# A change to a kernel

A Trainium2 kernel in Tile. Each change is traced through the code before it is run; then its result is given, and at the end why.

## The inputs

From the reference program:

~~~python
kernel_name = 'mk_gnn_resnorm_d1_gnn_r8_718a2d'
~~~

The reference program's inputs, by name, type and shape:

~~~text
x: float32 [6250, 64]
src: int32 [206250]
dst: int32 [206250]
edge_attr_64: float32 [206250, 64]
L0_gnn_Wq: float32 [3, 64, 64]
L0_gnn_bq: float32 [3, 64]
L0_gnn_Wk: float32 [3, 64, 64]
L0_gnn_bk: float32 [3, 64]
L0_gnn_Wv: float32 [3, 64, 64]
L0_gnn_bv: float32 [3, 64]
L0_gnn_We: float32 [3, 64, 64]
L0_gnn_Ws: float32 [3, 64, 64]
L0_gnn_bs: float32 [3, 64]
L0_gnn_ln_gamma: float32 [2, 64]
L0_gnn_ln_beta: float32 [2, 64]
~~~

## The kernel

This version passes the check below. Parts that the changes do not touch are left out, as marked.

~~~python
from contextlib import ExitStack
import concourse.bass as bass
import concourse.tile as tile
from concourse import mybir
from concourse.bass import ds
from concourse.masks import make_identity
from concourse._compat import with_exitstack
F32 = mybir.dt.float32
I32 = mybir.dt.int32
BF16 = mybir.dt.bfloat16
AF = mybir.ActivationFunctionType
ALU = mybir.AluOpType
AX = mybir.AxisListType
ENG = mybir.EngineType
P = 128
D = 64
L = 3
T = 4
CH = T * P
BIG = 1.0e30
M_INIT = -1.0e20
NONE = 1.0e6
EPS = 1e-5
W = 32
BITS = 5
FAR = 2.0**100
GS = 4
LB = 4
FB = 6
KB = 8
PICKS = (1, 2)
LEAD = 4
@with_exitstack
def general_path(
    ctx: ExitStack,
    tc: tile.TileContext,
    x: bass.AP,
# ... lines 38 to 52 left out
):
    nc = tc.nc
    N = out.shape[0]
    NB = x.shape[0] // P
    NC = dst.shape[0]
    GS = 4
    groups = [(g, min(GS, NB - g)) for g in range(0, NB, GS)]
    J = -(-NC * NB // P)
    const = ctx.enter_context(tc.tile_pool(name="const", bufs=1))
    dram = ctx.enter_context(tc.tile_pool(name="dram", bufs=1, space=bass.MemoryType.DRAM))
    state = ctx.enter_context(tc.tile_pool(name="state", bufs=1))
    psum = ctx.enter_context(tc.tile_pool(name="psum", bufs=2, space=bass.MemoryType.PSUM))
    def ps(tag):
        return psum.tile([P, 512], F32, tag=tag, name=f"ps_{tag}")
    ident = const.tile([P, P], F32, name="ident")
    make_identity(nc, ident)
    wcat = const.tile([D, L, 3 * D], F32, name="wcat")
    bcat = const.tile([P, L, 3 * D], F32, name="bcat")
# ... lines 71 to 74 left out
    wq = const.tile([D, L, D], F32, name="wq")
    nc.sync.dma_start(wq, Wq.rearrange("l i o -> i l o"))
    bqT = const.tile([D, L], F32, name="bqT")
    with nc.allow_non_contiguous_dma(reason="three columns"):
        nc.scalar.dma_start(bqT, bq.rearrange("l o -> o l"))
    we = const.tile([D, L, D], F32, name="we")
    nc.sync.dma_start(we, We.rearrange("l i o -> i l o"))
    ev = const.tile([P, L, D], F32, name="ev")
    nc.sync.dma_start(ev[D:P], We.rearrange("l i o -> i l o"))
    eq = const.tile([D, L, P], F32, name="eq")
    pw = ps("a")
    for i in range(L):
        nc.vector.tensor_copy(ev[:D, i, :], ident[:D, :D])
# ... lines 88 to 90 left out
    gb = const.tile([P, L - 1, 2, D], F32, name="gb")
    nc.scalar.dma_start(gb[:, :, 0, :], gamma.partition_broadcast(P))
    nc.scalar.dma_start(gb[:, :, 1, :], beta.partition_broadcast(P))
    eps = const.tile([P, 1], F32, name="eps")
    nc.vector.memset(eps, EPS)
    src_sb = const.tile([P, NC * T], I32, name="src_sb")
    nc.scalar.dma_start(src_sb, src)
    y = state.tile([P, NB, D], F32, name="y")
    nc.sync.dma_start(y, x.rearrange("(b p) d -> p b d", p=P))
    sk = state.tile([P, NB, D], F32, name="sk")
    qq = state.tile([P, NB * P], F32, name="qq")
    acc = state.tile([P, NB * P], F32, name="acc")
    meta = state.tile([P, NB, 3], F32, name="meta")
    pairs = dram.tile([P * J, 2], I32, name="pairs")
    n_pairs = const.tile([1, 1], I32, name="n_pairs")
    with tc.tile_pool(name="plan", bufs=1) as plan:
        NK = -(-NC // P)
        rows = plan.tile([P, NK, CH], I32, name="rows")
        first = plan.tile([P, NK], F32, name="first")
        last = plan.tile([P, NK], F32, name="last")
        nc.vector.memset(first, NONE)
        nc.vector.memset(last, -1.0)
        for k in range(NK):
            n = min(P, NC - k * P)
            nc.sync.dma_start(rows[:n, k, :], dst[k * P : k * P + n, :])
            nc.vector.tensor_reduce(first[:n, k : k + 1], rows[:n, k, :], AX.X, ALU.min)
            nc.vector.tensor_reduce(last[:n, k : k + 1], rows[:n, k, :], AX.X, ALU.max)
        nc.vector.tensor_scalar(first, first, -float(P), None, ALU.add)
        base = plan.tile([P, NB], F32, name="base")
        nc.gpsimd.iota(base, pattern=[[P, NB]], base=0, channel_multiplier=0, allow_small_or_imprecise_dtypes=True)
        chunk = plan.tile([P, NK], F32, name="chunk")
        nc.gpsimd.iota(chunk, pattern=[[P, NK]], base=0, channel_multiplier=1, allow_small_or_imprecise_dtypes=True)
        c_lo = plan.tile([P, NK], F32, name="c_lo")
        nc.vector.tensor_scalar(c_lo, chunk, -NONE, None, ALU.add)
        c_hi = plan.tile([P, NK], F32, name="c_hi")
        nc.vector.tensor_scalar(c_hi, chunk, 1.0, None, ALU.add)
        p_lo, p_hi = ps("a"), ps("s")
        for k in range(NK):
            has = plan.tile([P, NB], F32, tag="has", bufs=2, name="has")
            nc.vector.tensor_scalar(has, base, first[:, k : k + 1], None, ALU.is_gt)
            nc.vector.scalar_tensor_tensor(has, base, last[:, k : k + 1], has, ALU.is_le, ALU.mult)
            for col, p in ((c_lo, p_lo), (c_hi, p_hi)):
                m = plan.tile([P, NB], F32, tag="m", bufs=4, name="m")
                nc.vector.tensor_scalar(m, has, col[:, k : k + 1], None, ALU.mult)
                nc.tensor.transpose(p[:NB, k * P : (k + 1) * P], m, ident)
        span = plan.tile([NB, 3], F32, name="span")
        nc.vector.tensor_reduce(span[:, 0:1], p_lo[:NB, : NK * P], AX.X, ALU.min)
        nc.vector.tensor_scalar(span[:, 0:1], span[:, 0:1], NONE, None, ALU.add)
        nc.vector.tensor_reduce(span[:, 1:2], p_hi[:NB, : NK * P], AX.X, ALU.max)
        nc.vector.tensor_tensor(span[:, 2:3], span[:, 1:2], span[:, 0:1], ALU.subtract)
        nc.vector.tensor_scalar(span[:, 2:3], span[:, 2:3], 0.0, None, ALU.max)
        ones = plan.tile([NB, P], F32, name="ones")
        nc.vector.memset(ones, 1.0)
        spread = plan.tile([NB, 2, P], F32, name="spread")
        nc.vector.tensor_scalar(spread[:, 0, :], ones, span[:, 0:1], None, ALU.mult)
        nc.vector.tensor_scalar(spread[:, 1, :], ones, span[:, 2:3], None, ALU.mult)
        upto = plan.tile([NB, NB], F32, name="upto")
# ... lines 148 to 150 left out
        )
        p_end, p_first = ps("p"), ps("g")
        nc.tensor.matmul(p_end[:, :NB], spread[:, 1, :], upto, start=True, stop=True)
        nc.tensor.matmul(p_first[:, :NB], spread[:, 0, :], ident[:NB, :NB], start=True, stop=True)
        end = plan.tile([P, NB], F32, name="end")
        nc.vector.tensor_copy(end, p_end[:, :NB])
        shift = plan.tile([P, NB], F32, name="shift")
        nc.vector.tensor_copy(shift, p_first[:, :NB])
        step = plan.tile([P, NB], F32, name="step")
        if NB > 1:
            nc.vector.tensor_tensor(shift[:, 1:], shift[:, 1:], end[:, : NB - 1], ALU.subtract)
            nc.vector.tensor_tensor(step[:, : NB - 1], shift[:, 1:], shift[:, : NB - 1], ALU.subtract)
        pair = plan.tile([P, J], F32, name="pair")
        nc.gpsimd.iota(pair, pattern=[[1, J]], base=0, channel_multiplier=J, allow_small_or_imprecise_dtypes=True)
        of_b = plan.tile([P, J], F32, name="of_b")
        nc.vector.memset(of_b, 0.0)
        of_c = plan.tile([P, J], F32, name="of_c")
        nc.vector.tensor_scalar(of_c, pair, shift[:, 0:1], None, ALU.add)
        for b in range(NB - 1):
            past = plan.tile([P, J], F32, tag="past", bufs=2, name="past")
            nc.vector.tensor_scalar(past, pair, end[:, b : b + 1], None, ALU.is_ge)
            nc.vector.tensor_tensor(of_b, of_b, past, ALU.add)
            nc.vector.scalar_tensor_tensor(of_c, past, step[:, b : b + 1], of_c, ALU.mult, ALU.add)
        both = plan.tile([P, J, 2], I32, name="both")
        nc.vector.tensor_copy(both[:, :, 0], of_b)
# ... lines 176 to 187 left out
    def norm(pool, t, i):
        stat = pool.tile([P, NB], F32, tag="stat", name="stat", bufs=2)
        sq = pool.tile([P, NB, D], F32, tag="sq", name="sq", bufs=1)
        nc.vector.tensor_reduce(stat, t, AX.X, ALU.add)
        nc.vector.tensor_scalar(stat, stat, 1.0 / D, None, ALU.mult)
        nc.vector.tensor_tensor(t, t, stat.unsqueeze(2).to_broadcast([P, NB, D]), ALU.subtract)
        nc.scalar.activation(sq, t, AF.Square)
        var = pool.tile([P, NB], F32, tag="stat", name="var", bufs=2)
        nc.vector.tensor_reduce(var, sq, AX.X, ALU.add)
        nc.scalar.activation(var, var, AF.Sqrt, bias=eps, scale=1.0 / D)
        nc.vector.reciprocal(var, var)
        nc.vector.tensor_tensor(t, t, var.unsqueeze(2).to_broadcast([P, NB, D]), ALU.mult)
        if i is not None:
            for k, op in ((0, ALU.mult), (1, ALU.add)):
                nc.vector.tensor_tensor(t, t, gb[:, i, k : k + 1, :].to_broadcast([P, NB, D]), op)
    for layer in range(L):
        table = dram.tile([NB * P, 2 * D], F32, name=f"table{layer}")
        with tc.tile_pool(name=f"node{layer}", bufs=2) as work:
            for g, n in groups:
# ... lines 207 to 209 left out
                xT = work.tile([D, GS * P], F32, name="xT")
# ... lines 211 to 213 left out
                qT = work.tile([D, GS * P], F32, name="qT")
# ... lines 215 to 218 left out
                kv = work.tile([P, GS, 2 * D], F32, name="kv")
# ... lines 220 to 237 left out
        with tc.tile_pool(name=f"ahead{layer}", bufs=1) as ahead, tc.tile_pool(name=f"edge{layer}", bufs=2) as work:
# ... lines 239 to 246 left out
                feat = pipe.intermediate_tile([P, T, 3 * D], F32, name="feat")
# ... lines 248 to 260 left out
            def attend(pipe, iv, loaded):
# ... lines 262 to 269 left out
                cur = work.tile([P, 3], F32, name="cur", bufs=3)
                nc.vector.tensor_copy(cur, meta[:, ds(b, 1), :])
                q = work.tile([P, P], F32, name="q", bufs=3)
# ... lines 273 to 276 left out
                featT = work.tile([P, CH], F32, name="featT")
# ... lines 278 to 280 left out
                score = work.tile([P, CH], F32, name="score")
                nc.vector.tensor_scalar(score, to, cur[:, 0:1], -BIG, ALU.not_equal, ALU.mult)
                new = work.tile([P, 2], F32, name="new", bufs=3)
# ... lines 284 to 293 left out
                neg = work.tile([P, 1], F32, name="neg", bufs=3)
                nc.vector.tensor_scalar(neg, new[:, 0:1], -1.0, None, ALU.mult)
                keep = work.tile([P, 1], F32, name="keep", bufs=3)
                nc.scalar.activation(keep, cur[:, 1:2], AF.Exp, bias=neg)
                total_p = work.tile([P, 1], F32, name="total_p", bufs=3)
                prob = work.tile([P, CH], F32, name="prob")
# ... lines 300 to 303 left out
                probT = work.tile([P, CH], F32, name="probT")
# ... lines 305 to 317 left out
        with tc.tile_pool(name=f"post{layer}", bufs=2) as work:
            inv = work.tile([P, NB], F32, name="inv", bufs=1)
            nc.vector.tensor_scalar(inv, meta[:, :, 2], 1.0e-30, None, ALU.max)
            nc.vector.reciprocal(inv, inv)
            for g, n in groups:
                w = work.tile([P, GS, P], F32, name="w")
# ... lines 324 to 332 left out
                wT = work.tile([P, GS * P], F32, name="wT")
# ... lines 334 to 348 left out
    with tc.tile_pool(name="end", bufs=1) as work:
        x0 = work.tile([P, NB, D], F32, name="x0")
        nc.sync.dma_start(x0, x.rearrange("(b p) d -> p b d", p=P))
        top = work.tile([P, NB], F32, name="top")
        nc.vector.tensor_reduce(top, y, AX.X, ALU.max)
        nc.vector.tensor_tensor(y, y, top.unsqueeze(2).to_broadcast([P, NB, D]), ALU.subtract)
        ex = work.tile([P, NB, D], F32, name="ex")
        nc.scalar.activation(ex, y, AF.Exp)
        lse = work.tile([P, NB], F32, name="lse")
# ... lines 358 to 387 left out
):
    nc = tc.nc
    N = out.shape[0]
    NB = x.shape[0] // P
    NC = dst.shape[0]
    NK = -(-NC // P)
    R = P + 2
# ... lines 395 to 408 left out
    const = ctx.enter_context(tc.tile_pool(name="const", bufs=1))
    dram = ctx.enter_context(tc.tile_pool(name="dram", bufs=1, space=bass.MemoryType.DRAM))
    state = ctx.enter_context(tc.tile_pool(name="state", bufs=1))
    psum = ctx.enter_context(tc.tile_pool(name="psum", bufs=2, space=bass.MemoryType.PSUM))
    inputs = ctx.enter_context(tc.tile_pool(name="inputs", bufs=2))
    picks = ctx.enter_context(tc.tile_pool(name="picks", bufs=2))
    feats = ctx.enter_context(tc.tile_pool(name="feats", bufs=FB))
    tos = ctx.enter_context(tc.tile_pool(name="tos", bufs=3))
    turns = ctx.enter_context(tc.tile_pool(name="turns", bufs=1))
    ahead = ctx.enter_context(tc.tile_pool(name="ahead", bufs=3))
    work = ctx.enter_context(tc.tile_pool(name="work", bufs=2))
    small = ctx.enter_context(tc.tile_pool(name="small", bufs=3))
    nodes = ctx.enter_context(tc.tile_pool(name="nodes", bufs=2))
    def ps(tag):
        return psum.tile([P, 512], F32, tag=tag, name=f"ps_{tag}", bufs={"a": 3, "x": 2}.get(tag, 1))
    xins = [inputs.tile([P, NB, D], F32, name="xin")]
    start = inputs.tile([P, NB, D], F32, name="xin").rearrange("p b d -> p (b d)")
    MOST = max(PICKS)
    def picked(layer, k):
        return PICKS[k % len(PICKS)] if batches[k][1] == LB and (layer or k >= LEAD) else 0
    xts = [x] + [dram.tile([NB * P, D], F32, name=f"x{i}") for i in range(1, L)]
    HEAD = FB * LB * T
    src_a = const.tile([P, HEAD], I32, name="src_a")
    nc.sync.dma_start(src_a, src[:, :HEAD])
    src_b = const.tile([P, NC * T], I32, name="src_b")
    loaded = {}
    def fetch(layer, k):
        c0, m = batches[k]
        feat = feats.tile([P, LB, T, 2 * D], F32, name="feat")
        nc.sync.dma_start(
            feat[:, :m, :, D:].rearrange("p c t d -> p (c t) d"),
            ea[c0 : c0 + m].rearrange("c (t p) d -> p (c t) d", p=P),
        )
        loaded[layer, k] = feat
    def gather(layer, k):
        c0, m = batches[k]
        feat = loaded[layer, k]
        index = src_a if (c0 + m) * T <= HEAD else src_b
        for c in range(m):
            for t in range(T):
                if m == LB and c * T + t >= LB * T - picked(layer, k):
                    continue
                i = (c0 + c) * T + t
                nc.gpsimd.indirect_dma_start(
                    out=feat[:, c, t, :D],
                    out_offset=None,
                    in_=xts[layer][:, :],
                    in_offset=bass.IndirectOffsetOnAxis(ap=index[:, i : i + 1], axis=0),
                )
    ident = const.tile([P, P], F32, name="ident")
    make_identity(nc, ident)
    count = const.tile([P, 1], F32, name="count")
# ... lines 461 to 463 left out
    for k in range(NK):
        n = min(P, NC - k * P)
        nc.sync.dma_start(rows[k][:n, :], dst[k * P : k * P + n, :])
    ke = const.tile([D, 2, L, D], F32, name="ke")
    nc.scalar.dma_start(ke[:, 0], Wk.rearrange("l i o -> i l o"))
    nc.scalar.dma_start(ke[:, 1], We.rearrange("l i o -> i l o"))
    wq = const.tile([D, L, D], F32, name="wq")
    nc.scalar.dma_start(wq, Wq.rearrange("l i o -> i l o"))
    bqT = const.tile([D, L], F32, name="bqT")
    bkT = const.tile([D, L], F32, name="bkT")
# ... lines 474 to 476 left out
    ws = const.tile([D, L, D + 1], F32, name="ws")
    nc.scalar.dma_start(ws[:, :, :D], Ws.rearrange("l i o -> i l o"))
    sb = const.tile([P, L, D + 1], F32, name="sb")
    nc.scalar.dma_start(sb[:, :, :D], bs.partition_broadcast(P))
    def rows_of(g, n):
        y = nodes.tile([P, GS, D], F32, name="xr")[:, :n]
        nc.sync.dma_start(y, x[g * P : (g + n) * P, :].rearrange("(j p) d -> p j d", p=P))
        return y
    def enter(b0, b1):
        nc.sync.dma_start(xins[0][:, b0:b1], x[b0 * P : b1 * P, :].rearrange("(j p) d -> p j d", p=P))
# ... lines 487 to 493 left out
    spans = dram.tile([NK * P, 2], F32, name="spans")
    places = dram.tile([NC, BITS + 1, CH], BF16, name="places")
    base = const.tile([1, NC], I32, name="base")
    ends = turns.tile([1, NC, 2], F32, name="ends")
    span = const.tile([P, NK, 2], F32, name="span")
    tables = [dram.tile([(NB + 1) * P, R], F32, name=f"part{h}") for h in range(2)]
    empty = const.tile([P, R], F32, name="empty")
    qq = dram.tile([P, (NB + 1) * P], F32, name="qq")
    sk = state.tile([P, NB, D + 1], F32, name="sk")
    eps = const.tile([P, 1], F32, name="eps")
    def locate(k):
        n = min(P, NC - k * P)
        place = turns.tile([P, CH], F32, name="place")
        nc.vector.tensor_scalar(place[:n], rows[k][:n], float(N), span[:n, k, 0:1], ALU.min, ALU.subtract)
        bits = turns.tile([P, BITS + 1, CH], BF16, name="bits")
        nc.vector.memset(bits[:, BITS, :], 1.0)
        for b in reversed(range(BITS)):
            nc.vector.tensor_scalar(bits[:n, b, :], place[:n], 2.0**b, None, ALU.is_ge)
            if b:
                nc.vector.scalar_tensor_tensor(place[:n], bits[:n, b, :], -(2.0**b), place[:n], ALU.mult, ALU.add)
            yield
        nc.sync.dma_start(places[k * P : k * P + n], bits[:n])
    own = const.tile([P, 1], F32, name="own")
    nc.vector.tensor_copy(own, count)
    bit = const.tile([P, BITS + 1], F32, name="bit")
    for b in (6, 5) + tuple(reversed(range(BITS))):
        h = bit[:, min(b, BITS) : min(b, BITS) + 1]
        nc.vector.tensor_scalar(h, own, 2.0**b, None, ALU.is_ge)
        nc.vector.scalar_tensor_tensor(own, h, -(2.0**b), own, ALU.mult, ALU.add)
# ... lines 523 to 525 left out
    code = const.tile([P, LB * (BITS + 1)], F32, name="code")
    nc.vector.memset(code, 0.0)
    for j in range(LB):
        nc.vector.tensor_copy(
            code[j * W : (j + 1) * W, j * (BITS + 1) : (j + 1) * (BITS + 1)], bit[j * W : (j + 1) * W, :]
        )
    pc = ps("a")
    nc.tensor.transpose(pc[: LB * (BITS + 1), :P], code, ident)
    codeT = const.tile([LB * (BITS + 1), P], BF16, name="codeT")
    nc.vector.tensor_scalar(codeT, pc[: LB * (BITS + 1), :P], FAR, None, ALU.mult)
    nc.vector.memset(eps, EPS)
    nc.vector.memset(empty, 0.0)
    nc.vector.memset(empty[:, P : P + 1], -M_INIT)
    nc.vector.memset(span, 0.0)
    for k in range(NK):
        n = min(P, NC - k * P)
        nc.vector.tensor_reduce(span[:n, k, 0:1], rows[k][:n, :], AX.X, ALU.min)
        nc.vector.tensor_reduce(span[:n, k, 1:2], rows[k][:n, :], AX.X, ALU.max)
    nc.vector.tensor_scalar(span, span, float(N), None, ALU.min)
    nc.scalar.dma_start(qq[:, NB * P :], empty[:, :P])
    nc.sync.dma_start(spans.rearrange("(k p) two -> p k two", p=P), span)
# ... lines 547 to 549 left out
    eq = const.tile([D, L, P], F32, name="eq")
    def widen(i):
        pw = ps("a")
        for h in range(2):
            nc.tensor.transpose(pw[:D, h * D : (h + 1) * D], ke[:, h, i, :], ident[:D, :D])
        nc.vector.tensor_copy(eq[:, i, :], pw[:D, :P])
        nc.tensor.transpose(pw[:D, P : P + D], wq[:, i, :], ident[:D, :D])
        wqT = turns.tile([D, D], F32, name="wqT")
        nc.vector.tensor_copy(wqT, pw[:D, P : P + D])
        nc.tensor.matmul(pw[:D, P + D : P + D + 1], wqT, bkT[:, i : i + 1], start=True, stop=True)
        nc.tensor.matmul(
            pw[:, P + D + 1 : P + D + 2],
            bqT[:, i : i + 1].to_broadcast([D, P]),
            bkT[:, i : i + 1],
            start=True,
            stop=True,
        )
        nc.vector.tensor_scalar(ws[:, i, D:], pw[:D, P + D : P + D + 1], D**-0.5, None, ALU.mult)
        nc.vector.tensor_scalar(sb[:, i, D:], pw[:, P + D + 1 : P + D + 2], D**-0.5, None, ALU.mult)
    def judge():
        for _ in range(8):
            yield
        first, last = ends[:, :, 0], ends[:, :, 1]
        need = start[0:1, NK * CH : NK * CH + NC]
        nc.vector.memset(need, 0.0)
        for (g, n), c in zip(groups, done):
            if c < NC:
                nc.vector.memset(need[:, c:], float((g + n) * P))
                yield
        have = start[0:1, NK * CH + NC : NK * CH + 2 * NC]
        nc.vector.memset(have, float((GS - 1) * P))
        for k in range(2, len(groups) + 1):
            nodes_ready = (groups[k][0] - 1) * P if k < len(groups) else NB * P
            nc.vector.memset(have[:, 6 + k :], float(nodes_ready))
            yield
        odd = turns.tile([1, 4, NC], BF16, name="odd")
        nc.vector.memset(odd, 0.0)
        nc.vector.tensor_tensor(odd[:, 0, :], last, first, ALU.subtract)
        nc.vector.tensor_scalar(odd[:, 0, :], odd[:, 0, :], float(W), None, ALU.is_ge)
        yield
        if NC > 2:
            nc.vector.tensor_tensor(odd[:, 1, : NC - 2], last[:, : NC - 2], first[:, 2:], ALU.is_ge)
        nc.vector.tensor_tensor(odd[:, 2, :], need, first, ALU.is_gt)
        yield
        nc.vector.tensor_tensor(odd[:, 3, :], first, have, ALU.is_gt)
        worst = turns.tile([1, 1], F32, name="worst")
        nc.vector.tensor_reduce(worst, odd.rearrange("o k c -> o (k c)"), AX.X, ALU.max)
        nc.vector.tensor_copy(irregular, worst)
    ve = const.tile([P, L, D], F32, name="ve")
    bvb = const.tile([P, L, D], F32, name="bvb")
    gb = const.tile([P, L - 1, 2, D], F32, name="gb")
    NT = NC // LB
    NH = -(-NB // KB)
    steps = [P * 2**b for b in range((NB - 1).bit_length())]
    LOW = KB.bit_length() - 1
    assert NT <= P
    keyT = const.tile([NT, MOST * P], F32, name="keyT")
    which = const.tile([P, MOST, NT, KB], BF16, name="which")
    rank = const.tile([P, NH], F32, name="rank")
    nc.gpsimd.iota(rank, pattern=[[P, NH]], base=0, channel_multiplier=1, allow_small_or_imprecise_dtypes=True)
    def keys():
        nc.scalar.dma_start(src_b, src)
        yield
        key = turns.tile([P, MOST, NT], F32, name="key")
        low = turns.tile([P, MOST, NT], F32, name="low")
        h = turns.tile([P, 2, MOST, NT], F32, name="bits_of")
        tiles = src_b[:, : NT * LB * T].rearrange("p (k t) -> p t k", t=LB * T)
        nc.vector.tensor_copy(key, tiles[:, LB * T - MOST :, :])
        nc.vector.memset(low, 0.0)
        for b in reversed(range(len(steps))):
            nc.vector.tensor_scalar(h[:, 0], key, float(steps[b]), None, ALU.is_ge)
            nc.vector.scalar_tensor_tensor(key, h[:, 0], -float(steps[b]), key, ALU.mult, ALU.add)
            if b < LOW:
                nc.vector.scalar_tensor_tensor(low, h[:, 0], 2.0**b, low, ALU.mult, ALU.add)
            elif b == len(steps) - 1:
                nc.vector.tensor_scalar(h[:, 1], h[:, 0], float(steps[b - LOW]), None, ALU.mult)
            else:
                nc.vector.scalar_tensor_tensor(h[:, 1], h[:, 0], float(steps[b - LOW]), h[:, 1], ALU.mult, ALU.add)
            yield
        if len(steps) > LOW:
            nc.vector.tensor_tensor(key, key, h[:, 1], ALU.add)
        for b in range(KB):
            nc.vector.tensor_scalar(which[:, :, :, b], low, float(b), None, ALU.is_equal)
        yield
        pt = ps("p")
        for s in range(MOST):
            nc.tensor.transpose(pt[:NT, s * P : (s + 1) * P], key[:, s, :], ident)
        nc.vector.tensor_copy(keyT, pt[:NT, : MOST * P])
    hots = {}
    def aim(layer, k):
        if k >= len(batches) or not picked(layer, k):
            return
        n = picked(layer, k) * P
        pk = ps("p")[:, :n]
        nc.tensor.matmul(
            pk, ident[:NT, k : k + 1].to_broadcast([NT, P]), keyT[:, MOST * P - n :], start=True, stop=True
        )
        hot = picks.tile([P, NH, MOST * P], F32, name="hot")
        for h in reversed(range(NH)):
            nc.vector.tensor_scalar(hot[:, h, :n], pk, rank[:, h : h + 1], None, ALU.is_equal)
        hots[layer, k] = hot
    def pick(layer, k):
        if k >= len(batches) or not picked(layer, k):
            return
        hot = hots.pop((layer, k))
        n = picked(layer, k)
        for s in range(n):
            px = ps("x").rearrange("p (b d) -> p b d", b=KB)
            for h in range(NH):
                b0, b1 = h * KB, min((h + 1) * KB, NB)
                nc.tensor.matmul(
                    px[:, : b1 - b0, :].rearrange("p b d -> p (b d)"),
# ... lines 662 to 666 left out
                if h == NH // 2:
                    yield
            rows = picks.tile([P, KB, D], F32, name="rows_of_b", bufs=1)
            nc.vector.tensor_tensor(
                rows, px, which[:, MOST - n + s, k, :].unsqueeze(2).to_broadcast([P, KB, D]), ALU.mult
            )
            nc.vector.tensor_reduce(
                loaded[layer, k][:, LB - 1, T - n + s, :D], rows.rearrange("p b d -> p d b"), AX.X, ALU.add
            )
            yield
    def late():
        for g, n in groups + [(NB, 1)]:
            for h in range(2):
                nc.scalar.dma_start(
                    tables[h][g * P : (g + n) * P, :].rearrange("(b p) c -> p b c", p=P),
                    empty.unsqueeze(1).to_broadcast([P, n, R]),
                )
            if g == 0:
# ... lines 685 to 689 left out
            elif g // GS < L:
                widen(g // GS)
            yield
        for k in range(1, NK):
            yield from locate(k)
    def project(layer, g, n, y):
        pt = ps("a")
        for j in range(n):
            nc.tensor.transpose(pt[:D, j * P : (j + 1) * P], y[:, j, :], ident)
        xT = nodes.tile([D, GS * P], F32, name="xT")
        nc.vector.tensor_copy(xT[:, : n * P], pt[:D, : n * P])
        yield
        pq = ps("a")
        nc.tensor.matmul(pq[:D, : n * P], wq[:, layer, :], xT[:, : n * P], start=True, stop=True)
        qT = nodes.tile([D, GS * P], F32, name="qT")
        nc.scalar.activation(qT[:, : n * P], pq[:D, : n * P], AF.Identity, bias=bqT[:, layer : layer + 1])
        pk = ps("g")[:, : n * (D + 1)].rearrange("p (j c) -> p j c", j=n)
        for j in range(n):
            nc.tensor.matmul(pk[:, j, :], xT[:, j * P : (j + 1) * P], ws[:, layer, :], start=True, stop=True)
        pe = ps("p")
        nc.tensor.matmul(pe[:, : n * P], eq[:, layer, :], qT[:, : n * P], start=True, stop=True)
        qs = nodes.tile([P, GS * P], F32, name="qs")
        nc.scalar.activation(qs[:, : n * P], pe[:, : n * P], AF.Copy, scale=D**-0.5)
        nc.sync.dma_start(qq[:, g * P : (g + n) * P], qs[:, : n * P])
        nc.vector.tensor_tensor(
            sk[:, g : g + n, :], pk, sb[:, layer : layer + 1, :].to_broadcast([P, n, D + 1]), ALU.add
        )
    def begin(g, n):
        yield from project(0, g, n, xins[0][:, g : g + n])
    def norm(t, n, i):
        stat = small.tile([P, GS, nc.vector.BN_STATS_DIM], F32, name="stat")
        mv = small.tile([P, GS, nc.vector.BN_AGGR_DIM], F32, name="mv")
        for j in range(n):
            nc.vector.bn_stats(out=stat[:, j, :], in_=t[:, j, :])
        for j in range(n):
            nc.vector.bn_aggr(out=mv[:, j, :], in_=stat[:, j, :])
        dev = small.tile([P, GS], F32, name="dev")[:, :n]
        nc.scalar.activation(dev, mv[:, :n, 1], AF.Sqrt, bias=eps)
        yield
        nc.vector.reciprocal(dev, dev)
        for j in range(n):
            nc.vector.tensor_scalar(
                t[:, j, :], t[:, j, :], mv[:, j, 0:1], dev[:, j : j + 1], ALU.subtract, ALU.mult
            )
        if i is not None:
            for k, op in ((0, ALU.mult), (1, ALU.add)):
                nc.vector.tensor_tensor(t, t, gb[:, i, k : k + 1, :].to_broadcast([P, n, D]), op)
    def finish(layer, g, n):
        at_end = g + n == NB
        both = nodes.tile([P, 2, GS, R], F32, name="both")
        for h in range(2):
            nc.sync.dma_start(
                both[:, h, :n, :], tables[h][g * P : (g + n) * P, :].rearrange("(j p) c -> p j c", p=P)
            )
        xr = rows_of(g, n) if layer == L - 1 else None
        yield
        mm = small.tile([P, 2, GS], F32, name="mm")[:, :, :n]
        qb = sk[:, g : g + n, D].unsqueeze(1).to_broadcast([P, 2, n])
        nc.vector.tensor_tensor(mm, qb, both[:, :, :n, P], ALU.subtract)
        top = small.tile([P, GS], F32, name="top")[:, :n]
        nc.vector.tensor_tensor(top, mm[:, 0], mm[:, 1], ALU.max)
        nc.vector.tensor_tensor(mm, mm, top.unsqueeze(1).to_broadcast([P, 2, n]), ALU.subtract)
        nc.scalar.activation(mm, mm, AF.Exp)
        if at_end and layer < L - 1:
            nc.scalar.preload_act_table(AF.Sqrt)
        yield
        w = nodes.tile([P, 2, GS, P], F32, name="w", bufs=1)
        nc.vector.tensor_tensor(
            w[:, :, :n, :], both[:, :, :n, :P], mm.unsqueeze(3).to_broadcast([P, 2, n, P]), ALU.mult
        )
        nc.vector.tensor_tensor(w[:, 0, :n], w[:, 0, :n], w[:, 1, :n], ALU.add)
        yield
        pt = ps("a")
        for j in range(n):
            nc.tensor.transpose(pt[:, j * P : (j + 1) * P], w[:, 0, j, :], ident)
        wT = nodes.tile([P, GS * P], F32, name="wT")
        nc.scalar.copy(wT[:, : n * P], pt[:, : n * P])
        el = small.tile([P, 2, GS], F32, name="el")[:, :, :n]
        nc.vector.tensor_tensor(el, mm, both[:, :, :n, P + 1], ALU.mult)
        inv = small.tile([P, GS], F32, name="inv")
        has = small.tile([P, GS], F32, name="has")[:, :n]
# ... lines 771 to 774 left out
        vb = nodes.tile([P, GS, D], F32, name="vb")[:, :n]
        nc.vector.tensor_tensor(
            vb,
            bvb[:, layer : layer + 1, :].to_broadcast([P, n, D]),
            has.unsqueeze(2).to_broadcast([P, n, D]),
            ALU.mult,
        )
        nc.vector.tensor_tensor(vb, vb, sk[:, g : g + n, :D], ALU.add)
        yield
        po = ps("g")[:, : n * D].rearrange("p (j d) -> p j d", d=D)
        for j in range(n):
            nc.tensor.matmul(po[:, j, :], wT[:, j * P : (j + 1) * P], ve[:, layer, :], start=True, stop=True)
        if layer < L - 1:
            if g == 0:
                xins.append(inputs.tile([P, NB, D], F32, name="xin"))
            y = xins[layer + 1][:, g : g + n]
        else:
            y = nodes.tile([P, GS, D], F32, name="y")[:, :n]
# ... lines 793 to 797 left out
        if layer < L - 1:
            yield from norm(y, n, layer)
            nc.sync.dma_start(
                xts[layer + 1][g * P : (g + n) * P, :].rearrange("(j p) d -> p j d", p=P), y
            )
            written.add((layer, g))
            yield
            yield from project(layer + 1, g, n, y)
            return
        top = small.tile([P, GS], F32, name="high")[:, :n]
        nc.vector.tensor_reduce(top, y, AX.X, ALU.max)
        nc.vector.tensor_tensor(y, y, top.unsqueeze(2).to_broadcast([P, n, D]), ALU.subtract)
        ex = nodes.tile([P, GS, D], F32, name="ex")[:, :n]
        nc.scalar.activation(ex, y, AF.Exp)
        if at_end:
            nc.scalar.preload_act_table(AF.Ln)
        nc.vector.tensor_tensor(y, y, xr, ALU.add)
        yield
        lse = small.tile([P, GS], F32, name="lse")
        nc.vector.tensor_reduce(lse[:, :n], ex, AX.X, ALU.add)
        nc.scalar.activation(lse[:, :n], lse[:, :n], AF.Ln)
        if at_end:
            nc.scalar.preload_act_table(AF.Sqrt)
        yield
        for j in range(n):
            nc.vector.tensor_scalar(y[:, j, :], y[:, j, :], lse[:, j : j + 1], None, ALU.subtract)
        yield from norm(y, n, None)
        full = min(n, N // P - g)
        if full:
            nc.sync.dma_start(out[g * P : (g + full) * P, :].rearrange("(j p) d -> p j d", p=P), y[:, :full])
        if full < n:
            nc.sync.dma_start(out[(g + full) * P :, :], y[: N - (g + full) * P, full, :])
    active = []
    written = set()
    def advance():
        for g in list(active):
            if next(g, active) is active:
                active.remove(g)
    class Unit:
        def __init__(self, layer, c, m):
            self.layer, self.c, self.m = layer, c, m
            self.b = []
            self.featT = []
            self.q = ahead.tile([P, LB, W], F32, name="q")
            self.to = tos.tile([LB * (BITS + 1), CH], BF16, name="to")
            nc.sync.dma_start(
                self.to[: m * (BITS + 1), :], places[c : c + m].rearrange("c b e -> (c b) e")
            )
        def ask(self, j):
            c = self.c + j
            b = nc.values_load(
                base[0:1, c : c + 1],
                engines=(ENG.SP,),
                min_val=0,
                max_val=NB * P,
                skip_runtime_bounds_check_because="the least of a chunk's nodes, NB*128 at most",
            )
            self.b.append(b)
            nc.sync.dma_start(self.q[:, j, :], qq[:, ds(b, W)])
        def feat(self, j):
            c = self.c + j
            return loaded[self.layer, c // LB][:, c % LB]
        def turn(self, j):
            featT = work.tile([P, CH], F32, name="featT", bufs=LB + 2)
            self.featT.append(featT)
            pt = ps("a")
            for t in range(T):
                nc.tensor.transpose(pt[:, t * P : (t + 1) * P], self.feat(j)[:, t, :], ident)
            nc.scalar.copy(featT, pt)
        def scores(self):
            k, n = self.m * (BITS + 1), self.m * W
            self.p_s = ps("s")
            nc.tensor.matmul(self.p_s[:n], codeT[:k, :n], self.to[:k, :], start=True, stop=False)
            for j in range(self.m):
                nc.tensor.matmul(
                    self.p_s[j * W : (j + 1) * W, :], self.q[:, j, :], self.featT[j], start=False, stop=True
                )
            self.part = work.tile([P, R], F32, name="part", bufs=4)
            top = small.tile([P, 1], F32, name="most")
            nc.vector.tensor_reduce(top[:n], self.p_s[:n], AX.X, ALU.max)
            neg = self.part[:n, P : P + 1]
            nc.vector.tensor_scalar(neg, top[:n], -1.0, -M_INIT, ALU.mult, ALU.min)
            self.prob = work.tile([P, CH], F32, name="prob")
            nc.scalar.activation(
                self.prob[:n], self.p_s[:n], AF.Exp, bias=neg, accum_out=self.part[:n, P + 1 : P + 2]
            )
        def weights(self):
            n = self.m * W
            p_t = ps("p").rearrange("p (t n) -> p t n", t=T)
            for t in range(T):
                nc.tensor.transpose(p_t[:, t, :n], self.prob[:n, t * P : (t + 1) * P], ident[:n, :n])
            self.probT = work.tile([P, T, P], F32, name="probT")
            nc.vector.tensor_copy(self.probT[:, :, :n], p_t[:, :, :n])
        def sums(self):
            p_g = ps("g")
            for t in range(T):
                for j in range(self.m):
                    nc.tensor.matmul(
                        p_g[j * W : (j + 1) * W, :P],
                        self.probT[:, t, j * W : (j + 1) * W],
                        self.feat(j)[:, t, :],
                        start=(t == 0),
                        stop=(t == T - 1),
                    )
            n = self.m * W
            nc.scalar.copy(self.part[:n, :P], p_g[:n, :P])
        def store(self):
            for j, b in enumerate(self.b):
                nc.sync.dma_start(
                    tables[(self.c + j) % 2][ds(b, W), :], self.part[j * W : (j + 1) * W, :]
                )
    widen(0)
    first = begin(*groups[0])
    next(first)
    rest = locate(0)
    next(rest), next(rest)
    next(first, None)
    next(rest), next(rest)
    for _ in first:
        pass
    for _ in rest:
        pass
    nc.vector.tensor_copy(base, ends[:, :, 0])
    active.append(begin(*groups[1]))
    active.append(keys())
    active.append(late())
    active.append(judge())
    advance()
    waiting = [begin(g, n) for g, n in groups[2:]]
    chunks = {}
    NU = len(units)
    CLOSE = NU - 5
    def ask(layer, u):
        if u < NU:
            chunks[layer, u] = Unit(layer, *units[u])
            for j in range(units[u][1]):
                chunks[layer, u].ask(j)
    def room(layer, k):
        if k < len(batches):
            fetch(layer, k)
            gather(layer, k)
        elif layer + 1 < L and k - len(batches) < FB:
            fetch(layer + 1, k - len(batches))
    class Line:
        def __init__(self, layer):
            self.layer = layer
            self.todo = list(zip(done, groups))
            self.scored = self.weighed = self.summed = self.stored = 0
        def sums(self, to):
            for u in range(self.summed, to):
                chunks[self.layer, u].sums()
                if units[u][1] == LB or u == NU - 1:
                    room(self.layer, u + FB if units[u][1] == LB else len(batches) - 1 + FB)
                self.summed = u + 1
        def weights(self, to):
            for u in range(self.weighed, to):
                chunks[self.layer, u].weights()
                self.weighed = u + 1
        def scores(self, to):
            for u in range(self.scored, to):
                chunks[self.layer, u].scores()
                self.scored = u + 1
        def store(self):
            for u in range(self.stored, self.summed):
                chunks[self.layer, u].store()
                self.stored = u + 1
            ended = sum(units[self.stored - 1]) if self.stored else 0
            while self.todo and self.todo[0][0] <= ended:
                active.append(finish(self.layer, *self.todo.pop(0)[1]))
    def step(n=1):
        for _ in range(n):
            if waiting:
                active.append(waiting.pop(0))
            advance()
    ask(0, 0)
    for layer in range(L):
        line = Line(layer)
        if picked(layer, 0):
            assert all((layer - 1, g) in written for g, n in groups)
            aim(layer, 0)
            for _ in pick(layer, 0):
                pass
        aim(layer, 1)
        for u in range(NU - 2):
            close = u >= CLOSE
            this = chunks[layer, u]
            picking = pick(layer, u + 1)
            line.sums(u - 2)
            line.weights(u - 1)
            line.scores(u)
            this.turn(0)
            step(1 + close)
            ask(layer, u + 1)
            next(picking, None)
            aim(layer, u + 2)
            this.turn(1)
            line.store()
            step(1 + close)
            next(picking, None)
            if close:
                line.sums(u - 1)
                line.weights(u)
            this.turn(2)
            line.store()
            step(1 + close)
            next(picking, None)
            next(picking, None)
            if close:
                line.sums(u)
            line.store()
            assert next(picking, None) is None
            this.turn(3)
            step(1 + close)
        ask(layer, NU - 1)
        rest, last = chunks[layer, NU - 2], chunks[layer, NU - 1]
        line.scores(NU - 2)
        if layer + 1 < L:
            ask(layer + 1, 0)
        rest.turn(0)
        line.weights(NU - 2)
        step(2)
        for j in range(1, rest.m):
            rest.turn(j)
        line.sums(NU - 2)
        line.store()
        step(2)
        line.scores(NU - 1)
        line.weights(NU - 1)
        step(2)
        last.turn(0)
        line.scores(NU)
        line.sums(NU - 1)
        line.store()
        line.weights(NU)
        line.sums(NU)
        line.store()
        while active:
            advance()
        if layer + 1 < L:
            assert all((layer, g) in written for g, n in groups)
            for k in range(FB):
                if (layer + 1, k) not in loaded:
                    fetch(layer + 1, k)
                gather(layer + 1, k)
def kernel_body(tc: tile.TileContext, *args):
    nc = tc.nc
    with tc.tile_pool(name="flag", bufs=1) as pool:
        irregular = pool.tile([1, 1], I32, name="irregular")
        with tc.manual_schedule(engines={ENG.PE, ENG.DVE, ENG.Activation, ENG.SP, ENG.Pool}):
            main_path(tc, *args, irregular)
        flag = nc.values_load(irregular[0:1, 0:1], min_val=0, max_val=1, skip_runtime_bounds_check_because="a comparison")
        with tc.If(flag > 0):
            general_path(tc, *args)
_W = ["Wq", "bq", "Wk", "bk", "Wv", "bv", "We", "Ws", "bs", "ln_gamma", "ln_beta"]
def kernel(**inputs):
# ... lines 1053 to 1056 left out
    N, E = x.shape[0], src.shape[0]
    NP, NC = -(-N // P) * P, -(-E // CH)
    EP = NC * CH
# ... lines 1060 to 1071 left out
    args = [nc.dram_tensor(n, a.shape, mybir.dt.from_np(a.dtype), kind="ExternalInput").ap() for n, a in arrays.items()]
    args.append(nc.dram_tensor("out_0", (N, D), F32, kind="ExternalOutput").ap())
# ... lines 1074 to 1078 left out
~~~

## The check

Each version is built for the chip and then run in the instruction-level simulator with its race detector on. The run must end, and the outputs must be finite and agree with the reference within bounds. A version can fail by a data race, a semaphore race, a deadlock, NaN or inf, wrong values, a read of memory that it has not written, or a refusal by the build. The simulator fills memory that was never written with NaN and refuses most reads of bytes that still belong to an earlier tile. Tile gives a tile its slot at its first write; tiles of one tag take their slots in the order in which the code first writes them, while other ready work may be reordered; a deadlock over slots is found when the kernel is built.

## Change 1, to the kernel above

~~~diff
--- before.py
+++ after.py
@@ -28,7 +28,7 @@
 LB = 4
 FB = 6
 KB = 8
-PICKS = (1, 2)
+PICKS = (1,)
 LEAD = 4
 @with_exitstack
 def general_path(
@@ -580,7 +580,7 @@
         nc.vector.memset(have, float((GS - 1) * P))
         for k in range(2, len(groups) + 1):
             nodes_ready = (groups[k][0] - 1) * P if k < len(groups) else NB * P
-            nc.vector.memset(have[:, 6 + k :], float(nodes_ready))
+            nc.vector.memset(have[:, 7 + k :], float(nodes_ready))
             yield
         odd = turns.tile([1, 4, NC], BF16, name="odd")
         nc.vector.memset(odd, 0.0)
@@ -706,6 +706,7 @@
         pk = ps("g")[:, : n * (D + 1)].rearrange("p (j c) -> p j c", j=n)
         for j in range(n):
             nc.tensor.matmul(pk[:, j, :], xT[:, j * P : (j + 1) * P], ws[:, layer, :], start=True, stop=True)
+        yield
         pe = ps("p")
         nc.tensor.matmul(pe[:, : n * P], eq[:, layer, :], qT[:, : n * P], start=True, stop=True)
         qs = nodes.tile([P, GS * P], F32, name="qs")
@@ -828,11 +829,13 @@
         if full < n:
             nc.sync.dma_start(out[(g + full) * P :, :], y[: N - (g + full) * P, full, :])
     active = []
+    ending = []
     written = set()
-    def advance():
-        for g in list(active):
-            if next(g, active) is active:
-                active.remove(g)
+    def advance(those=None):
+        those = active if those is None else those
+        for g in list(those):
+            if next(g, those) is those:
+                those.remove(g)
     class Unit:
         def __init__(self, layer, c, m):
             self.layer, self.c, self.m = layer, c, m
@@ -872,14 +875,14 @@
                 nc.tensor.matmul(
                     self.p_s[j * W : (j + 1) * W, :], self.q[:, j, :], self.featT[j], start=False, stop=True
                 )
-            self.part = work.tile([P, R], F32, name="part", bufs=4)
+            self.part = work.tile([P, 2, R], F32, name="part", bufs=4)
             top = small.tile([P, 1], F32, name="most")
             nc.vector.tensor_reduce(top[:n], self.p_s[:n], AX.X, ALU.max)
-            neg = self.part[:n, P : P + 1]
+            neg = self.part[:n, 0, P : P + 1]
             nc.vector.tensor_scalar(neg, top[:n], -1.0, -M_INIT, ALU.mult, ALU.min)
             self.prob = work.tile([P, CH], F32, name="prob")
             nc.scalar.activation(
-                self.prob[:n], self.p_s[:n], AF.Exp, bias=neg, accum_out=self.part[:n, P + 1 : P + 2]
+                self.prob[:n], self.p_s[:n], AF.Exp, bias=neg, accum_out=self.part[:n, 0, P + 1 : P + 2]
             )
         def weights(self):
             n = self.m * W
@@ -888,23 +891,28 @@
                 nc.tensor.transpose(p_t[:, t, :n], self.prob[:n, t * P : (t + 1) * P], ident[:n, :n])
             self.probT = work.tile([P, T, P], F32, name="probT")
             nc.vector.tensor_copy(self.probT[:, :, :n], p_t[:, :, :n])
+            nc.vector.tensor_copy(self.part[:n, 1, P:], self.part[:n, 0, P:])
         def sums(self):
-            p_g = ps("g")
+            p_g = ps("g")[:, : 2 * P].rearrange("p (h c) -> p h c", h=2)
+            n = self.m * W
+            c = self.c % LB
+            batch = loaded[self.layer, self.c // LB]
             for t in range(T):
-                for j in range(self.m):
+                for j in range(0, self.m, 2):
+                    w = min(2, self.m - j)
                     nc.tensor.matmul(
-                        p_g[j * W : (j + 1) * W, :P],
-                        self.probT[:, t, j * W : (j + 1) * W],
-                        self.feat(j)[:, t, :],
+                        p_g[j * W : (j + w) * W, :w, :],
+                        self.probT[:, t, j * W : (j + w) * W],
+                        batch[:, c + j : c + j + w, t, :],
                         start=(t == 0),
                         stop=(t == T - 1),
                     )
-            n = self.m * W
-            nc.scalar.copy(self.part[:n, :P], p_g[:n, :P])
+            w = min(2, self.m)
+            nc.scalar.copy(self.part[:n, :w, :P], p_g[:n, :w, :])
         def store(self):
             for j, b in enumerate(self.b):
                 nc.sync.dma_start(
-                    tables[(self.c + j) % 2][ds(b, W), :], self.part[j * W : (j + 1) * W, :]
+                    tables[(self.c + j) % 2][ds(b, W), :], self.part[j * W : (j + 1) * W, j % 2, :]
                 )
     widen(0)
     first = begin(*groups[0])
@@ -963,12 +971,16 @@
                 self.stored = u + 1
             ended = sum(units[self.stored - 1]) if self.stored else 0
             while self.todo and self.todo[0][0] <= ended:
-                active.append(finish(self.layer, *self.todo.pop(0)[1]))
+                ending.append(finish(self.layer, *self.todo.pop(0)[1]))
     def step(n=1):
         for _ in range(n):
             if waiting:
                 active.append(waiting.pop(0))
             advance()
+    def close_up(n=1):
+        step(n)
+        for _ in range(n):
+            advance(ending)
     ask(0, 0)
     for layer in range(L):
         line = Line(layer)
@@ -986,20 +998,20 @@
             line.weights(u - 1)
             line.scores(u)
             this.turn(0)
-            step(1 + close)
+            close_up(2) if close else close_up()
             ask(layer, u + 1)
             next(picking, None)
             aim(layer, u + 2)
             this.turn(1)
             line.store()
-            step(1 + close)
+            close_up(2) if close else step()
             next(picking, None)
             if close:
                 line.sums(u - 1)
                 line.weights(u)
             this.turn(2)
             line.store()
-            step(1 + close)
+            close_up(2) if close else step()
             next(picking, None)
             next(picking, None)
             if close:
@@ -1007,7 +1019,7 @@
             line.store()
             assert next(picking, None) is None
             this.turn(3)
-            step(1 + close)
+            close_up(2) if close else step()
         ask(layer, NU - 1)
         rest, last = chunks[layer, NU - 2], chunks[layer, NU - 1]
         line.scores(NU - 2)
@@ -1015,15 +1027,15 @@
             ask(layer + 1, 0)
         rest.turn(0)
         line.weights(NU - 2)
-        step(2)
+        close_up(2)
         for j in range(1, rest.m):
             rest.turn(j)
         line.sums(NU - 2)
         line.store()
-        step(2)
+        close_up(2)
         line.scores(NU - 1)
         line.weights(NU - 1)
-        step(2)
+        close_up(2)
         last.turn(0)
         line.scores(NU)
         line.sums(NU - 1)
@@ -1031,8 +1043,8 @@
         line.weights(NU)
         line.sums(NU)
         line.store()
-        while active:
-            advance()
+        while active or ending:
+            close_up()
         if layer + 1 < L:
             assert all((layer, g) in written for g, n in groups)
             for k in range(FB):
~~~

### Trace

1. The hunks in order:
- `PICKS = (1,)`: `MOST` becomes 1, so `keyT`, `which`, `hot` and `key` shrink.
- `have[:, 7 + k :]` replaces `6 + k` in `judge`.
- `project` gains a `yield` between the `pk` matmuls (PSUM tag "g") and `pe = ps("p")`.
- `ending` list, and `advance(those)`.
- `part` becomes [P, 2, R], with `neg` and `accum_out` in half 0.
- `weights` copies columns P: of half 0 to half 1 on DVE.
- `sums` writes `p_g` as [P, 2, P] with paired chunks, and one ACT copy evacuates it.
- `store` reads half `j % 2`.
- `store` in `Line` appends finishes to `ending`; `close_up` runs `step(n)` and then n advances of `ending`. The main loop calls it once per u outside `close`; the tail loops on both lists.

2. PICKS. Does every index still fit with `MOST` = 1? In `aim`, n = 128 and `keyT[:, MOST * P - n :]` is columns 0 to 127, filled by the single transpose s = 0. In `pick`, `which[:, MOST - n + s, k, :]` is index 0, and the reduced rows go to t = T - 1 + 0 = 3 of chunk LB - 1. `gather` skips c * T + t >= 15, which is exactly that tile. The generator shows two yields (h == NH // 2 and the end of s), so four `next` calls exhaust it and the assert holds. Some lines of `pick` are left out; nothing printed there changes.

3. `have`. Does the bound match the later projection? The old `begin` of group k finished at step k: popped at step k - 1 for its first piece, second piece at step k. With three pieces it finishes at step k + 1. Group 1 gets its first piece in the advance before the loop, its second at step 1 and its third at step 2. If units hold four chunks, chunks 4u+4 to 4u+7 are asked after step 4u+1, so groups up to 4u are stored. For c = 4u+7 the new bound takes k = 4u, promising groups up to 4u - 1. For u = 0, c = 7 keeps (GS-1)*P, which is group 0, already complete. The shift by one covers the delay.

4. `sums` pairing. For j = 0, `p_g[0:64, :2, :]` gets `probT[:, t, 0:64]` against `batch[:, c : c+2, t, :]`: 64 output columns of weights and a moving size of 2 × 128 = 256, which is 1 KiB of one bank. For j = 2 the output starts at partition 64. Row block 0 is meaningful in half 0 and block 1 in half 1; `store` picks `j % 2`, which agrees. The `start` flags clear quadrants 0-1 and 2-3 separately; the PSUM page gives the zero region as the bank times the written quadrants, so the pairs do not clear each other. For m = 3 the copy would read half 1 of rows 64 to 95 without a write; whether a unit has m = 3 lies in unprinted lines, so this stays open.

5. `part`. Who writes half 1 before `store`? Columns P: come from the DVE copy in `weights`, after the ACT `accum_out` in `scores`; columns :P come from the ACT copy in `sums`. All precede `store`. Growth is 4 × 130 × 4 = 2080 bytes per partition, while `hot` and `keyT` shrink.

6. The new `yield` in `project`. What stays live across it? `pk = ps("g")...` is written by the PE matmuls before the yield. Its only reader, `nc.vector.tensor_tensor(sk[:, g : g + n, :], pk, ...)`, is the last statement, after the yield. The buffer count is `{"a": 3, "x": 2}.get(tag, 1)`, so "g" has one slot. Formerly the matmuls and the reader lay in one piece with no other "g" tile between them. The question is whether another "g" tile is first written between the two pieces.

7. Start-up first. `next(first)` makes xT, `next(first, None)` now stops with pk live, the next two `locate` pieces use no PSUM, and `for _ in first` reads pk. That closes. Between successive `begin`s in `active`, list order runs group k's third piece before group k+1's second, so those two do not overlap either.

8. Next `begin` against `Line.sums`. `line.sums(u - 2)` first does something at u = 3 (range(0, 1)). Twelve steps precede it; at step 12 group 12, if it exists, has just run its second piece and holds pk. `sums(0)` then asks for `ps("g")`. The group count is not printed, so this instance depends on size.

9. `finish` against `Line.sums`, which occurs in layers 0 and 1 whatever that count. Advances of a finish: 1 loads, 2 `mm`/Exp, 3 `w`, 4 transposes and `vb`, 5 `po = ps("g")` and the first part of `norm`, 6 end of `norm` and store, 7 xT, 8 pk matmuls, 9 the pk reader. Outside `close`, `ending` advances once per u, after `turn(0)`. A finish doing advance 8 in iteration u does advance 9 only in iteration u+1. In between, iteration u+1 opens with `line.sums(u - 1)`, `line.weights(u)`, `line.scores(u + 1)`. `sums` makes a new "g" tile whose first PE matmul must wait for pk's release, that is, for the DVE add of advance 9.

10. Can DVE reach that add? Ahead of it in code order, `weights` issues `nc.vector.tensor_copy(self.probT...)`, which needs transposes that come after the `sums` matmuls on PE, and `scores` issues a reduce of `p_s`, also from later PE work. `main_path` runs inside `tc.manual_schedule(engines={ENG.PE, ENG.DVE, ...})`, taken here as keeping the written order on those queues. The PSUM page calls the VectorE queue strict FIFO and says matmuls start and complete in program order. So PE waits for DVE's add, while DVE waits behind a copy that needs PE: a cycle.

11. The same overlap would exist inside `ending` if two finishes stood close enough together. If finish A is at advance 8 and a younger B at advance 5 in the same pass, B's `po = ps("g")` follows A's pk matmuls while A's reader comes in the next pass. Moving finishes to `ending` slows them and does not keep pk and other "g" tiles apart.

12. Weighing. The pairing, the halves, the picks and the bound hold on what is printed; the m = 3 case is possible only. The single "g" slot held across the new yield is requested again before its reader in written order, in any layer with a following one. Forecast: a slot deadlock, most likely reported when the kernel is built.

Verdict before the run: it deadlocks (chance of passing: 7 in 100).

### Result

The version deadlocked.

~~~text
DeadlockException: Deadlock detected!
Tile feat_1099 (needed by I-1103, InstDMACopy from kernel.py::452) is waiting for a slot of tag 'feat' (without tag= or offset=, a tile's tag is its name) of pool 'feats' (bufs=6); all of that tag's slots are held by feat_132, feat_182, feat_233, feat_283, feat_333, feat_380.
Tile ps_g_1089 (needed by I-1090, InstMatmult from kernel.py::903) is waiting for a slot of tag 'g' of pool 'psum' (bufs=1); all of that tag's slots are held by ps_g_1086.
If the tiles on a line above must be live at the same time, raise bufs= for their tag or give some of them another tag.
  line 1086, in kernel: with tile.TileContext(nc) as tc:
~~~

## Trying a fix

Steps 8 and 10 found it: ps_g_1089, awaited by I-1090 in `sums`, needs the slot of ps_g_1086, likely `pk` held across the new `yield`. feat_1099 is the seventh batch, fetched after the first unit's sums. Reading `pk` before the `yield` also covers steps 9 and 11.

~~~diff
--- before.py
+++ after.py
@@ -707,4 +707,7 @@
         for j in range(n):
             nc.tensor.matmul(pk[:, j, :], xT[:, j * P : (j + 1) * P], ws[:, layer, :], start=True, stop=True)
+        nc.vector.tensor_tensor(
+            sk[:, g : g + n, :], pk, sb[:, layer : layer + 1, :].to_broadcast([P, n, D + 1]), ALU.add
+        )
         yield
         pe = ps("p")
@@ -713,7 +716,4 @@
         nc.scalar.activation(qs[:, : n * P], pe[:, : n * P], AF.Copy, scale=D**-0.5)
         nc.sync.dma_start(qq[:, g * P : (g + n) * P], qs[:, : n * P])
-        nc.vector.tensor_tensor(
-            sk[:, g : g + n, :], pk, sb[:, layer : layer + 1, :].to_broadcast([P, n, D + 1]), ALU.add
-        )
     def begin(g, n):
         yield from project(0, g, n, xins[0][:, g : g + n])
~~~

The add follows the `pk` matmuls in one piece, so no other "g" tile comes between them; the added `yield` stays. Only `qT` crosses it, with two slots. The add needs nothing from `pe`, and `sk` keeps its values. The main risk is a fault hidden so far: a unit with m = 3 copies half 1 of partitions 64 to 95, which its matmuls never write. Passing is still likelier than not. Chance of passing: 77 in 100.

The patched version passed the check.

The run confirms that reading `pk` ahead of the new `yield` cures the deadlock; the patched version was not run on a chip. The `yield` and every other part of the change stay. The add now enters the DVE order one piece earlier than in change 1, in the same piece as its matmuls. The m = 3 copy in `sums` rests on left-out lines and is not proven safe; each row block's own half alone could be copied there.

## Why change 1 failed

A single-slot tile must have its last reader issued before other code first writes a tile of the same tag, whenever that other code holds up the queue on which the reader stands. The one slot of "g" comes from `.get(tag, 1)`. The fixed order comes from `manual_schedule`, taken here as keeping the written order on the engines that it names. Before the change no `yield` stood between the `pk` matmuls and the add.

On a chip. The build stops while the instructions are being ordered, so no program exists and nothing reaches a chip.

The trace in hindsight. Steps 6 and 10 decided it, and they hold. The message bears out step 8, which named the first `sums` at u = 3 but left the case at "depends on size". Step 9's route through `finish` and step 11's overlap were not reached: the ordering stopped in layer 0, likely before any `finish` had been started. Step 9's "whatever that count" rests on `done`, whose lines are left out. The m = 3 doubt of step 4 stays in the patched version, and with the tested inputs the check raised nothing against it.

To carry over. When a `yield` is put into a generator that interleaves with other code under a fixed engine order, list each single-slot tile live across it, and check whether other code takes that tag before the tile's last reader is issued.
